# A change to a kernel

A Trainium2 kernel in Tile. Each change is traced through the code before it is run; then its result is given, and at the end why.

## The inputs

From the reference program:

~~~python
kernel_name = 'mk_adj_preln_d4_adj_64_105c52'
~~~

The reference program's inputs, by name, type and shape:

~~~text
x: float32 [3327, 64]
adj: float32 [3327, 3327]
L0_gnn_att_W: float32 [128, 1]
L0_gnn_att_b: float32 [1]
L1_gnn_weight: float32 [64, 64]
L1_gnn_bias: float32 [64]
L2_gnn_W_gat: float32 [64, 64]
L2_gnn_a_gat: float32 [128, 1]
L2_gnn_w_ih_e: float32 [192, 128]
L2_gnn_w_hh_e: float32 [192, 64]
L2_gnn_b_ih_e: float32 [192]
L2_gnn_b_hh_e: float32 [192]
L2_gnn_w_ih_n: float32 [192, 64]
L2_gnn_w_hh_n: float32 [192, 64]
L2_gnn_b_ih_n: float32 [192]
L2_gnn_b_hh_n: float32 [192]
L3_gnn_r: float32 [1]
L3_gnn_w_att: float32 [128, 1]
L3_gnn_b_att: float32 [1]
~~~

## The kernel

This version passes the check below. Parts that the changes do not touch are left out, as marked.

~~~python
import math
from contextlib import ExitStack
import concourse.bass as bass
import concourse.tile as tile
from concourse import mybir
from concourse.masks import make_identity
from concourse._compat import with_exitstack
F32 = mybir.dt.float32
BF = mybir.dt.bfloat16
F8 = mybir.dt.float8e4
AF = mybir.ActivationFunctionType
OP = mybir.AluOpType
AX = mybir.AxisListType
PSUM = bass.MemoryType.PSUM
N = 3327
P = 128
T = 26
NP = T * P
D = 64
BK = 416
LN2 = math.log(2.0)
MIN_NORM = 1e-15
CLIP = 1.0 - 1e-7
LN_EPS = 1e-5
G0, G1, G2, G3 = -0.3851200397, -1.4315723663, 0.0289761757, 1.8129648238
X2_MIN = 22.0
ARTANH_CLIP = 0.5 * math.log((2.0 - 2.0 ** -23) * 2.0 ** 23)
@with_exitstack
def tile_gnn4(ctx: ExitStack, tc: tile.TileContext, x, adjT, att0, b0, w1, bias1, w_gat, a_gat,
              wih_e, whh_e, bih_e, bhh_e, wih_n, whh_n, bih_n, bhh_n, r3, att3, b3, out):
    nc = tc.nc
    V, G, A, PE = nc.vector, nc.gpsimd, nc.scalar, nc.tensor
    const = ctx.enter_context(tc.tile_pool(name="const", bufs=1))
    ident = const.tile([P, P], F32, name="ident")
    make_identity(nc, ident)
    offdiag = const.tile([P, P], F32, name="offdiag")
    V.tensor_scalar(offdiag, ident, -1.0, 1.0, op0=OP.mult, op1=OP.add)
    ones_bf = const.tile([P, P], BF, name="ones_bf")
    V.memset(ones_bf, 1.0)
    def column(value, name):
        t = const.tile([P, 1], F32, name=name)
        V.memset(t, value)
        return t
    one_c = column(1.0, "one_c")
    tiny_c = column(1e-19, "tiny_c")
    nodes = const.tile([P, T], F32, name="nodes")
    V.memset(nodes, 1.0)
    G.affine_select(out=nodes, in_=nodes, pattern=[[-P, T]], compare_op=OP.is_gt, fill=0.0,
                    base=N, channel_multiplier=-1)
    k_c = column(1.0 - 2.0 * G1, "k_c")
    shift_c = column(G2 - G1, "shift_c")
    X = const.tile([P, T, D], F32, name="X")
    X2 = X.rearrange("p (h t) d -> p h t d", h=2)
    dcol = const.tile([P, T], F32, name="dcol")
# ... lines 55 to 57 left out
    diag = const.tile([P, NP], BF, name="diag")
    G.tensor_tensor(diag.rearrange("p (t i) -> p t i", t=T), ident[:, None, :].to_broadcast([P, T, P]),
                    dcol[:, :, None].to_broadcast([P, T, P]), op=OP.mult)
    def wide(t, n=D):
        return t[:, :, None].to_broadcast([P, T, n])
    def bcast_rows(dram, n=1):
        return bass.AP(tensor=dram.tensor, offset=dram.offset, ap=[[0, P], [1, n]])
    def sqrt_(pool, src, name):
        s0 = pool.tile(list(src.shape), F32, name=name)
        rc = pool.tile(list(src.shape), F32, name=name + "_r")
        A.activation(s0, src, AF.Sqrt)
        V.reciprocal(rc, s0)
        V.tensor_mul(rc, rc, src)
        V.tensor_add(s0, s0, rc)
        V.tensor_scalar(s0, s0, 0.5, None, op0=OP.mult)
        return s0
    def norm_relu(pool, h, dst=None):
        s = pool.tile([P, T], F32, name="ln_s")
        V.reduce_sum(s, X, axis=AX.X)
        V.tensor_scalar(s, s, 1.0 / D, None, op0=OP.mult)
        V.tensor_sub(h, X, wide(s))
        sq = pool.tile([P, T, D], F32, name="ln_sq")
        V.tensor_mul(sq, h, h)
        v = pool.tile([P, T], F32, name="ln_v")
        V.reduce_sum(v, sq, axis=AX.X)
        V.tensor_scalar(v, v, 1.0 / D, LN_EPS, op0=OP.mult, op1=OP.add)
        sd = sqrt_(pool, v, "ln_sd")
        V.reciprocal(sd, sd)
        V.tensor_mul(h, h, wide(sd))
        if dst is not None:
            h = h.rearrange("p (o k) d -> p o k d", o=2)
        V.tensor_scalar(h if dst is None else dst, h, 0.0, None, op0=OP.max)
    def to_columns(psum, dst, src, rows, post=None):
        for t0 in range(0, T, 4):
            n = min(4, T - t0)
            pt = psum.tile([P, 4 * P], F32, name="pt")
            for k in range(n):
                PE.transpose(pt[:rows, k * P:(k + 1) * P], src[:, t0 + k, :], ident)
            A.activation(dst[:, t0 * P:(t0 + n) * P], pt[:rows, :n * P], AF.Copy)
    def to_rows(psum, src, rows, use):
        per = 512 // rows
        for t0 in range(0, T, per):
            n = min(per, T - t0)
            pt = psum.tile([P, 512], F32, name="pt")
            for k in range(n):
                PE.transpose(pt[:, k * rows:(k + 1) * rows], src[:, (t0 + k) * P:(t0 + k + 1) * P],
                             ident[:rows, :rows])
            use(t0, n, pt[:, :n * rows].rearrange("p (t d) -> p t d", d=rows))
    def split3(pool, src, name):
        shape = list(src.shape)
        rest = pool.tile(shape, F32, name=name + "_rest")
        parts = []
        for k in range(3):
            part = pool.tile(shape, BF, name=f"{name}_{k}")
            V.tensor_copy(part, src if k == 0 else rest)
            if k < 2:
                V.tensor_sub(rest, src if k == 0 else rest, part)
            parts.append(part)
        return parts
    def drop_diagonal(a, b, c0, w):
        lo, hi = max(b * P, c0), min((b + 1) * P, c0 + w)
        if lo < hi:
            s = a[:, lo - c0:hi - c0]
            G.tensor_tensor(s, s, offdiag[:, lo - b * P:hi - b * P], op=OP.mult,
                            **({"saturate": False} if a.dtype == F8 else {}))
    def move(tp, hs, x2, m, s, q, r, min_norm2, um, maxn2, isqc):
        def dot(a, b_, name):
            prod = tp.tile([P, T, D], F32, name="prod", bufs=2)
            V.tensor_mul(prod, a, b_)
            o = tp.tile([P, T], F32, name=name)
            V.reduce_sum(o, prod, axis=AX.X)
            return o
        def axpby(a, xx, b_, yy, name):
            o = tp.tile([P, T, D], F32, name=name)
            o2 = tp.tile([P, T, D], F32, name="prod", bufs=2)
            V.tensor_mul(o, xx, wide(a))
            V.tensor_mul(o2, yy, wide(b_))
            V.tensor_add(o, o, o2)
            return o
        ca = dot(hs, m, "ca")
        V.scalar_tensor_tensor(ca, ca, 2.0, s, op0=OP.mult, op1=OP.subtract)
        if q is not None:
            V.tensor_sub(ca, ca, q)
        bx = tp.tile([P, T], F32, name="bx")
        V.tensor_scalar(bx, x2, -1.0, 1.0, op0=OP.mult, op1=OP.add)
        vv = axpby(ca, hs, bx, m, "vv")
        f = tp.tile([P, T], F32, name="f")
        V.tensor_scalar(f, bx, MIN_NORM, None, op0=OP.max)
        th = tp.tile([P, T], F32, name="th")
        if r is None:
            V.tensor_mul(vv, vv, wide(f))
            p2 = dot(vv, vv, "p2")
            by = tp.tile([P, T], F32, name="by")
            V.tensor_scalar(by, p2, -1.0, 1.0, op0=OP.mult, op1=OP.add)
            g = tp.tile([P, T], F32, name="g")
            V.tensor_scalar(g, by, MIN_NORM, None, op0=OP.max)
            V.reciprocal(g, g)
            t = tp.tile([P, T], F32, name="t")
# ... lines 156 to 163 left out
            second = tp.tile([P, T, D], F32, name="second")
# ... lines 165 to 179 left out
        V.tensor_scalar(xy, xy, 2.0, 1.0, op0=OP.mult, op1=OP.add)
        a1 = tp.tile([P, T], F32, name="a1")
# ... lines 182 to 185 left out
        V.tensor_scalar(y2, y2, MIN_NORM, None, op0=OP.max)
# ... lines 187 to 189 left out
        V.tensor_scalar(n2, n2, maxn2, None, op0=OP.max)
# ... lines 191 to 197 left out
    def hyperbolic_series(att, b_att, r, min_norm, min_norm2, ok, masks=None):
        W = 512
        NF = 12
        with ExitStack() as st:
            pers = st.enter_context(tc.tile_pool(name="hs", bufs=1))
            rows = pers.tile([P, T, D + 1], F32, name="rows")
            hs = pers.tile([P, T, D], F32, name="hs")
            x2 = pers.tile([P, T], F32, name="x2")
            ia = pers.tile([P, T], F32, name="ia")
            XT = pers.tile([P, NP], F32, name="XT")
            ET = pers.tile([D, NP], BF, name="ET")
            FT = pers.tile([D, NP], BF, name="FT")
            pick = pers.tile([NF, P], BF, name="pick")
            right = pers.tile([P, T], F32, name="right")
            M = pers.tile([P, T, D + 1], F32, name="M")
            root = pers.tile([P, T], F32, name="root")
            maxn2 = pers.tile([P, 1], F32, name="maxn2")
            um = pers.tile([P, 1], F32, name="um")
            isqc = pers.tile([P, 1], F32, name="isqc")
            with tc.tile_pool(name="hsp", bufs=1) as tp, tc.tile_pool(name="hsps", bufs=2, space=PSUM) as ps:
                wlr = tp.tile([P, 2, D], F32, name="wlr")
                nc.sync.dma_start(wlr, bcast_rows(att, 2 * D).rearrange("p (k d) -> p k d", k=2))
                bcol = tp.tile([P, 1], F32, name="bcol")
                nc.scalar.dma_start(bcol, bcast_rows(b_att))
                E = tp.tile([P, T, D], F32, name="E")
                F = tp.tile([P, T, D], F32, name="F")
                G.memset(E, 0.0)
                G.memset(F, 0.0)
                pick32 = tp.tile([NF, P], F32, name="pick32")
# ... lines 227 to 230 left out
                def both(t, k, n):
                    return t.rearrange("p t (g c) -> p t g c", g=2)[:, :, :, k:k + n]
                def twice(t):
                    return t[:, :, None, :].to_broadcast([P, T, 2, t.shape[-1]])
                def parts3(x_, name):
                    o = tp.tile([P, T, 3], F32, name=name)
                    lo = tp.tile([P, T], F32, name=name + "_r")
                    pb = tp.tile([P, T], BF, name=name + "_b")
                    for k in range(3):
                        V.tensor_copy(pb, x_ if k == 0 else lo)
                        V.tensor_copy(o[:, :, k], pb)
                        if k < 2:
                            V.tensor_sub(lo, x_ if k == 0 else lo, o[:, :, k])
                    return o
                H = tp.tile([P, T, D], F32, name="H")
                norm_relu(tp, H)
                sq = tp.tile([P, T, D], F32, name="ln_sq")
# ... lines 248 to 253 left out
                else:
                    cc = tp.tile([P, 1], F32, name="cc")
# ... lines 256 to 264 left out
                good = tp.tile([P, T], F32, name="good")
# ... lines 266 to 269 left out
                ia2 = tp.tile([P, T], F32, name="ia2")
# ... lines 271 to 274 left out
                for t0 in range(0, T, 4):
                    n = min(4, T - t0)
                    pt = ps.tile([P, 4 * P], F32, name="pt")
# ... lines 278 to 293 left out
                z = tp.tile([P, T], F32, name="z")
                V.reciprocal(z, root)
                V.tensor_scalar(z, z, ARTANH_CLIP, None, op0=OP.mult)
                left = tp.tile([P, T], F32, name="left")
                for k, o in ((0, left), (1, right)):
                    sq = tp.tile([P, T, D], F32, name="ln_sq")
# ... lines 300 to 307 left out
            with tc.tile_pool(name="hsw", bufs=2) as wk, tc.tile_pool(name="hsps", bufs=3, space=PSUM) as ps, \
                    tc.tile_pool(name="hsacc", bufs=2, space=PSUM) as pa, \
# ... lines 310 to 312 left out
                K = len(tiles)
                acc, leftB, adjs, sigs, Ls, ys, later = {}, {}, {}, {}, {}, {}, {}
                def load(k):
                    c0, n, b2 = tiles[k]
                    adjs[k] = wk.tile([P, 2, W], F32, name="adj", bufs=4)[:, :, :n]
                    nc.sync.dma_start(adjs[k], adjT[2 * b2 * P:(2 * b2 + 2) * P, c0:c0 + n]
                                      .rearrange("(s p) i -> p s i", p=P))
                def left_of(k):
                    c0, n, b2 = tiles[k]
                    acc[c0] = pa.tile([P, W], F32, name="acc")
                    PE.matmul(acc[c0][:, :n], pick, FT[:NF, c0:c0 + n], start=True, stop=True)
                    leftB[c0] = wk.tile([P, W], F32, name="leftB")
                    V.tensor_copy(leftB[c0][:, :n], acc[c0][:, :n])
                def sigmoid(k):
                    c0, n, b2 = tiles[k]
                    sig = sigs[k] = wk.tile([P, 2, W], F32, name="sig", bufs=5)[:, :, :n]
# ... lines 329 to 338 left out
                def products(k):
                    c0, n, b2 = tiles[k]
                    L = Ls[k] = ps.tile([P, 2, W], F32, name="L")[:, :, :n]
                    blocks = [slice((2 * b2 + s) * P, (2 * b2 + s + 1) * P) for s in range(2)]
                    for s in range(2):
                        q = slice(s * D, (s + 1) * D)
                        PE.matmul(L[:, s, :], XT[q, blocks[s]], XT[q, c0:c0 + n], start=True, stop=False)
                    for s in range(2):
                        e = slice(s * 32, s * 32 + 9)
                        PE.matmul(L[:, s, :], ET[e, blocks[s]], FT[e, c0:c0 + n], start=False, stop=True)
                def square(k):
                    c0, n, b2 = tiles[k]
                    ys[k] = wk.tile([P, 2, W], F32, name="y")[:, :, :n]
                    A.activation(ys[k], Ls[k], AF.Square, scale=-0.5, bias=shift_c)
                def weights(k):
                    L, y, sig = Ls.pop(k), ys.pop(k), sigs[k]
                    V.scalar_tensor_tensor(L, y, G3, L, op0=OP.add, op1=OP.mult)
                    V.tensor_mul(sig, L, sig)
                def sums(k):
                    c0, n, b2 = tiles[k]
                    w = sigs.pop(k)
                    for s in range(2):
                        b = 2 * b2 + s
                        PE.matmul(acc[c0][:D + 1, :n], rows[:, b, :], w[:, s, :], start=b == 0, stop=b == T - 1)
                    if b2 == T // 2 - 1:
                        later[k + 2] = lambda: out_of(k, c0, n)
                def out_of(k, c0, n):
                    a = wk.tile([D + 1, W], F32, name="sum")
                    A.activation(a[:, :n], acc[c0][:D + 1, :n], AF.Copy)
                    later[k + 4] = lambda: back(k, c0, n, a)
                def back(k, c0, n, a):
                    for i in range(n // P):
                        PE.transpose(acc[c0][:, i * (D + 1):(i + 1) * (D + 1)], a[:, i * P:(i + 1) * P],
                                     ident[:D + 1, :D + 1])
                    later[k + 5] = lambda: to_m(c0, n)
                def to_m(c0, n):
                    t0, nt = c0 // P, n // P
                    A.activation(M[:, t0:t0 + nt, :], acc[c0][:, :nt * (D + 1)].rearrange(
                        "p (t d) -> p t d", d=D + 1), AF.Copy)
# ... lines 378 to 397 left out
            with tc.tile_pool(name="hse", bufs=1) as tp:
                def new(name):
                    return tp.tile([P, T], F32, name=name)
                def mul(name, a, b):
                    o = new(name)
                    V.tensor_mul(o, a, b)
                    return o
                def dot(a, b, name):
                    prod = tp.tile([P, T, D], F32, name="prod", bufs=2)
                    V.tensor_mul(prod, a, b)
                    o = new(name)
                    V.reduce_sum(o, prod, axis=AX.X)
                    return o
# ... lines 411 to 497 left out
                for a, b in ((hs, ah), (Mx, am)):
                    prod = tp.tile([P, T, D], F32, name="prod", bufs=2)
                    V.tensor_mul(prod, a, wide(b))
                    V.tensor_add(X, X, prod)
    def hyperbolic(att, b_att, r, min_norm, min_norm2):
        W = 2 * BK
        with ExitStack() as st:
            pers = st.enter_context(tc.tile_pool(name="hy", bufs=1))
            rows = pers.tile([P, T, D + 2], F32, name="rows")
            LdT = pers.tile([D + 2, NP], F32, name="LdT")
            L2T = pers.tile([D + 2, NP], F32, name="L2T")
            RT = pers.tile([D + 2, NP], F32, name="RT")
            leftB = pers.tile([P, NP], F32, name="leftB")
            accT = pers.tile([D + 2, NP], F32, name="accT")
            right = pers.tile([P, T], F32, name="right")
            floor = pers.tile([P, 1], F32, name="floor")
            um = pers.tile([P, 1], F32, name="um")
            maxn2 = pers.tile([P, 1], F32, name="maxn2")
            lns = pers.tile([P, 1], F32, name="lns")
            lnb = pers.tile([P, 1], F32, name="lnb")
# ... lines 518 to 520 left out
            with tc.tile_pool(name="hyp", bufs=1) as tp, tc.tile_pool(name="hyps", bufs=2, space=PSUM) as ps:
                w_l = tp.tile([D, 1], F32, name="w_l")
                w_r = tp.tile([D, 1], F32, name="w_r")
                nc.sync.dma_start(w_l, att[:D])
                nc.sync.dma_start(w_r, att[D:])
                bcol = tp.tile([P, 1], F32, name="bcol")
                nc.scalar.dma_start(bcol, bcast_rows(b_att))
                w_lb = tp.tile([D, P], F32, name="w_lb")
                V.tensor_copy(w_lb, w_l.to_broadcast([D, P]))
                H = tp.tile([P, T, D], F32, name="H")
                norm_relu(tp, H)
                sq = tp.tile([P, T, D], F32, name="sq")
# ... lines 533 to 541 left out
                else:
                    cc = tp.tile([P, 1], F32, name="cc")
# ... lines 544 to 547 left out
                    isqc = pers.tile([P, 1], F32, name="isqc")
# ... lines 549 to 560 left out
                rows2 = tp.tile([P, T, D + 2], F32, name="rows2")
# ... lines 562 to 564 left out
                z = tp.tile([P, T], F32, name="z")
                V.tensor_scalar(z, x2, floor, None, op0=OP.max)
                z = sqrt_(tp, z, "zs")
                zc = tp.tile([P, T], F32, name="zc")
                v = tp.tile([P, T], F32, name="zv")
                lu = tp.tile([P, T], F32, name="zlu")
                lv = tp.tile([P, T], F32, name="zlv")
# ... lines 572 to 581 left out
                xt = tp.tile([P, T, D], F32, name="xt")
# ... lines 583 to 585 left out
                sc = tp.tile([D + 2, 1], F32, name="sc")
# ... lines 587 to 589 left out
                xtT = tp.tile([D, NP], F32, name="xtT")
                to_columns(ps, xtT, xt, D)
                for k in range(NP // BK):
                    pl = ps.tile([P, BK], F32, name="pl")
                    PE.matmul(pl, w_lb, xtT[:, k * BK:(k + 1) * BK], start=True, stop=True)
                    V.tensor_copy(leftB[:, k * BK:(k + 1) * BK], pl)
                pr = ps.tile([P, T], F32, name="pr")
# ... lines 597 to 599 left out
            with tc.tile_pool(name="hyadj", bufs=3) as ap, tc.tile_pool(name="hyw", bufs=2) as wk, \
                    tc.tile_pool(name="hyps", bufs=3, space=PSUM) as ps, \
                    tc.tile_pool(name="hyacc", bufs=1, space=PSUM) as pa, \
                    tc.manual_schedule(engines={mybir.EngineType.Activation}):
                for c in range(NP // W):
                    c0 = c * W
                    acc = [pa.tile([D + 2, BK], F32, name=f"acc{h}") for h in range(2)]
                    for b2 in range(T // 2):
                        adj = ap.tile([P, 2, W], F32, name="adj")
                        nc.sync.dma_start(adj, adjT[2 * b2 * P:(2 * b2 + 2) * P, c0:c0 + W]
                                          .rearrange("(s p) i -> p s i", p=P))
                        sig = wk.tile([P, 2, W], F32, name="sig")
# ... lines 612 to 619 left out
                        for s in range(2):
                            b = 2 * b2 + s
                            dm = wk.tile([P, W], F32, name="dm")
                            df = wk.tile([P, W], F32, name="df")
                            for h in range(2):
                                cs = slice(c0 + h * BK, c0 + (h + 1) * BK)
                                hc = slice(h * BK, (h + 1) * BK)
                                den = ps.tile([P, BK], F32, name="den")
                                PE.matmul(den, LdT[:, b * P:(b + 1) * P], RT[:, cs], start=True, stop=True)
                                dd = ps.tile([P, BK], F32, name="dd")
# ... lines 630 to 633 left out
                            p = wk.tile([P, W], F32, name="p")
                            G.tensor_tensor(p, dm, df, op=OP.mult)
                            y = wk.tile([P, W], F32, name="y")
                            A.activation(y, p, AF.Ln, bias=tiny_c, scale=lns)
                            A.activation(y, y, AF.Exp, bias=lnb, scale=-0.5)
                            q = wk.tile([P, W], F32, name="q")
# ... lines 640 to 642 left out
                            z = wk.tile([P, W], F32, name="z")
                            V.tensor_mul(z, df, y)
                            V.tensor_scalar(z, z, -0.5, CLIP, op0=OP.mult, op1=OP.min)
                            v = wk.tile([P, W], F32, name="v")
# ... lines 647 to 649 left out
                        for s, (y, z, v) in enumerate(pair):
                            b = 2 * b2 + s
                            lu = wk.tile([P, W], F32, name="lu")
                            lv = wk.tile([P, W], F32, name="lv")
# ... lines 654 to 660 left out
                            w = wk.tile([P, W], F32, name="w")
# ... lines 662 to 667 left out
            with tc.tile_pool(name="hye", bufs=1) as tp, tc.tile_pool(name="hyps", bufs=2, space=PSUM) as ps:
                M = tp.tile([P, T, D + 2], F32, name="M")
# ... lines 670 to 672 left out
    def decay_sum():
        W = 4 * BK
        K = 128.0
        with ExitStack() as st:
            pers = st.enter_context(tc.tile_pool(name="dc", bufs=1))
            outT = pers.tile([D, NP], F32, name="outT")
            after = pers.tile([P, P], BF, name="after")
            ebias = pers.tile([P, 1], F32, name="ebias")
            V.memset(ebias, -K * LN2)
            bias = pers.tile([D, 1], F32, name="bias")
            nc.scalar.dma_start(bias, bias1)
            with tc.tile_pool(name="dcp", bufs=1) as tp, tc.tile_pool(name="dcps", bufs=2, space=PSUM) as ps:
                tri = tp.tile([P, P], F32, name="tri")
# ... lines 686 to 689 left out
                wt = tp.tile([D, D], F32, name="wt")
                nc.sync.dma_start(wt, w1)
                H = tp.tile([P, T, D], F32, name="H")
                norm_relu(tp, H)
                hT = tp.tile([D, NP], F32, name="hT")
                to_columns(ps, hT, H, D)
                sup = tp.tile([P, T, D], F32, name="sup")
                for t0 in range(0, T, 8):
                    n = min(8, T - t0)
                    pp = ps.tile([P, 8, D], F32, name="pp")
# ... lines 700 to 704 left out
            with tc.tile_pool(name="dcadj", bufs=4) as ap, tc.tile_pool(name="dcw", bufs=3) as wk, \
                    tc.tile_pool(name="dcps", bufs=2, space=PSUM) as ps, \
                    tc.tile_pool(name="dcacc", bufs=1, space=PSUM) as pa:
                for c in range(NP // W):
                    c0 = c * W
                    acc = [pa.tile([D, BK], F32, name=f"acc{h}") for h in range(4)]
                    S = None
                    for b in range(T - 1, -1, -1):
                        adj = ap.tile([P, W], F32, name="adj")
                        nc.sync.dma_start(adj, adjT[b * P:(b + 1) * P, c0:c0 + W])
                        mask = wk.tile([P, W], BF, name="mask")
                        V.tensor_scalar(mask, adj, 0.0, None, op0=OP.not_equal)
                        for g in range(2):
                            rk = ps.tile([P, 2, 512], F32, name="rk")
# ... lines 719 to 723 left out
                            e = wk.tile([P, 2, BK], F32, name="e")
                            A.activation(e, rk[:, :, :BK], AF.Exp, scale=-LN2, bias=ebias)
                            w = wk.tile([P, 2, BK], BF, name="w")
# ... lines 727 to 731 left out
                        if b:
                            S2 = wk.tile([P, W], BF, name="S")
# ... lines 734 to 737 left out
                            S = S2
                    for h in range(4):
                        A.activation(outT[:, c0 + h * BK:c0 + (h + 1) * BK], acc[h], AF.Identity, bias=bias)
            with tc.tile_pool(name="dcps", bufs=2, space=PSUM) as ps:
                to_rows(ps, outT, D, lambda t0, n, src: V.tensor_add(
                    X[:, t0:t0 + n, :], X[:, t0:t0 + n, :], src))
    def signed_gat():
        W = 2 * BK
        with ExitStack() as st:
            pers = st.enter_context(tc.tile_pool(name="gt", bufs=1))
            H = pers.tile([P, T, D], F32, name="H")
            hT = pers.tile([D, NP], F32, name="hT")
            ns = pers.tile([P, NP], F32, name="ns")
            cnt = pers.tile([P, NP], F32, name="cnt")
            val = pers.tile([P, NP], F32, name="val")
            bd = pers.tile([P, P], F32, name="bd")
            wpm = pers.tile([P, D], F32, name="wpm")
            a12 = pers.tile([P, P], F32, name="a12")
            swap = pers.tile([P, P], F32, name="swap")
# ... lines 757 to 762 left out
            acol = pers.tile([P, 2], F32, name="acol")
# ... lines 764 to 771 left out
            for k, wi, wh, bi, bh, rows_ in (("e", wih_e, whh_e, bih_e, bhh_e, 2 * D),
                                             ("n", wih_n, whh_n, bih_n, bhh_n, D)):
                wit = pers.tile([rows_, 3 * D], F32, name="wi" + k)
                wht = pers.tile([D, 3 * D], F32, name="wh" + k)
                bit = pers.tile([D, 3], F32, name="bi" + k)
                bht = pers.tile([D, 3], F32, name="bh" + k)
                brz = pers.tile([D, 3], F32, name="bs" + k)
# ... lines 779 to 784 left out
            with tc.tile_pool(name="gtp", bufs=1) as tp, tc.tile_pool(name="gtps", bufs=2, space=PSUM) as ps:
# ... lines 786 to 788 left out
            with tc.tile_pool(name="gtadj", bufs=3) as ap, tc.tile_pool(name="gtw", bufs=3) as wk, \
                    tc.tile_pool(name="gtacc", bufs=1, space=PSUM) as pa:
                for c in range(NP // W):
                    c0 = c * W
                    pn, pc, pv = ([pa.tile([P, BK], F32, name=f"{n}{h}") for h in range(2)]
                                  for n in ("pn", "pc", "pv"))
                    for b in range(T):
                        adj = ap.tile([P, W], F32, name="adj")
# ... lines 797 to 799 left out
                        for k, (op, sign) in enumerate(((OP.is_gt, 1.0), (OP.is_lt, -1.0))):
                            mk = wk.tile([P, W], BF, name=f"mask{k}")
                            V.tensor_scalar(mk, adj, 0.0, None, op0=op)
                            masks.append(mk)
                            vl = wk.tile([P, W], F32, name=f"value{k}")
# ... lines 805 to 821 left out
            esT = pers.tile([D, NP], F32, name="esT")
            oT = pers.tile([D, NP], F32, name="oT")
            with tc.tile_pool(name="gte", bufs=2) as tp, tc.tile_pool(name="gtps", bufs=1, space=PSUM) as ps:
                for k in range(NP // BK):
                    cs = slice(k * BK, (k + 1) * BK)
                    def mm(lhsT, rhs, name, rows_=P):
                        o = ps.tile([rows_, BK], F32, name=name)
                        PE.matmul(o, lhsT, rhs, start=True, stop=True)
                        t = tp.tile([rows_, BK], F32, name=name + "_s")
                        A.activation(t, o, AF.Copy)
                        return t
# ... lines 833 to 837 left out
                    for e, cn in ((e1, c1), (e2, c2)):
                        V.scalar_tensor_tensor(e, e, 0.2, e, op0=OP.mult, op1=OP.max)
                        none = tp.tile([P, BK], F32, name="none")
                        V.tensor_scalar(none, cn, 0.5, -9000000000000000.0, op0=OP.is_lt, op1=OP.mult)
                        V.tensor_add(e, e, none)
                    mx = tp.tile([P, BK], F32, name="mx")
# ... lines 844 to 854 left out
                    po = ps.tile([D, BK], F32, name="po")
                    PE.matmul(po, wpm, e1, start=True, stop=True)
                    A.activation(esT[:, cs], po, AF.Copy)
            with tc.tile_pool(name="gte", bufs=2) as tp, tc.tile_pool(name="gtps", bufs=2, space=PSUM) as ps:
                for k in range(NP // BK):
                    cs = slice(k * BK, (k + 1) * BK)
                    outs = []
                    for g, xin in (("e", ns[:, cs]), ("n", esT[:, cs])):
# ... lines 863 to 865 left out
                        for i, nm in enumerate(("pr", "pz")):
                            pg = ps.tile([D, BK], F32, name=nm)
                            PE.matmul(pg, wit[:, i * D:(i + 1) * D], xin, start=True, stop=False)
                            PE.matmul(pg, wht[:, i * D:(i + 1) * D], hc, start=False, stop=True)
                            sg = tp.tile([D, BK], F32, name="s" + nm)
                            A.activation(sg, pg, AF.Sigmoid, bias=brz[:, i:i + 1])
                            gate.append(sg)
                        pi = ps.tile([D, BK], F32, name="pi")
                        PE.matmul(pi, wit[:, 2 * D:], xin, start=True, stop=True)
                        ph = ps.tile([D, BK], F32, name="ph")
                        PE.matmul(ph, wht[:, 2 * D:], hc, start=True, stop=True)
                        nn = tp.tile([D, BK], F32, name="nn")
# ... lines 878 to 880 left out
                        o = tp.tile([D, BK], F32, name="o" + g)
# ... lines 882 to 886 left out
            with tc.tile_pool(name="gte", bufs=2) as tp, tc.tile_pool(name="gtps", bufs=2, space=PSUM) as ps:
                def use(t0, n, src):
                    o = tp.tile([P, 8, D], F32, name="o")
                    V.tensor_mul(o[:, :n, :], src, dcol[:, t0:t0 + n, None].to_broadcast([P, n, D]))
                    V.tensor_add(X[:, t0:t0 + n, :], X[:, t0:t0 + n, :], o[:, :n, :])
                to_rows(ps, oT, D, use)
    def to_pairs(psum, dst, src):
        for t0 in range(0, T // 2, 4):
            n = min(4, T // 2 - t0)
            pt = psum.tile([P, 4 * P], F32, name="pt")
            for k in range(n):
                t = t0 + k
                PE.transpose(pt[:, k * P:(k + 1) * P], src[:, t, :, :].rearrange("p o d -> p (o d)"), ident)
            A.activation(dst[:, t0 * P:(t0 + n) * P], pt[:, :n * P], AF.Copy)
    def from_pairs(psum, src, use, w=None):
        for t0 in range(0, T // 2, 4):
            n = min(4, T // 2 - t0)
            pt = psum.tile([P, 4, 2, D], F32, name="pt")
            for k in range(n):
                cs = slice((t0 + k) * P, (t0 + k + 1) * P)
                if w is None:
                    PE.transpose(pt[:, k, :, :], src[:, cs], ident)
                else:
                    PE.matmul(pt[:, k, :, :], src[:, cs], w, start=True, stop=True)
            use(t0, n, pt[:, :n, :, :].rearrange("p t h d -> p h t d"))
    CW = NP // 4
    LATE = range(3, 2 * T, 4)
    def quarters(k):
        c, b = k // T, T - 1 - k % T
        return adjT[b * P:(b + 1) * P, :].rearrange("p (o s i) -> p o s i", o=2, s=2)[:, :, c, :]
    def zeros_and_ones(same, adj, count):
        V.scalar_tensor_tensor(same, adj, 1.0, adj, op0=OP.is_equal, op1=OP.is_equal, accum_out=count)
    def gru_weights(pool):
        wg = pool.tile([P, P], F32, name="wg")
# ... lines 921 to 924 left out
        for wi, wh, bi, bh in ((wih_e, whh_e, bih_e, bhh_e), (wih_n, whh_n, bih_n, bhh_n)):
            g = len(gru)
            wt = pool.tile([P, 6, P], F32, name=f"gw{g}")
            G.memset(wt, 0.0)
            bt = pool.tile([P, 6], F32, name=f"gb{g}")
            brz = pool.tile([P, 3], F32, name=f"gs{g}")
# ... lines 931 to 939 left out
    def plain_decay(masks, zo, deg):
        K = 200.0
        steps = [(c, b) for c in range(2) for b in range(T - 1, -1, -1)]
        with ExitStack() as st:
            pers = st.enter_context(tc.tile_pool(name="pd", bufs=1))
            wk = st.enter_context(tc.tile_pool(name="pdw", bufs=3))
            outP = pers.tile([P, NP // 2], F32, name="outP")
            after = pers.tile([P, P], BF, name="after")
            rest = pers.tile([P, P], BF, name="rest")
            ebias = pers.tile([P, 1], F32, name="ebias")
            V.memset(ebias, -K * LN2)
            wt = pers.tile([P, P], F32, name="wt")
# ... lines 952 to 954 left out
            bias = pers.tile([P, D], F32, name="bias")
            nc.scalar.dma_start(bias, bcast_rows(bias1, D))
            adjs = {}
            def load(k):
                adjs[k] = wk.tile([P, 2, CW], F32, name="adj", bufs=4)
                nc.sync.dma_start(adjs[k], quarters(k))
            for k in range(4):
                load(k)
            with tc.tile_pool(name="pdp", bufs=1) as tp:
                tri = tp.tile([P, P], F32, name="tri")
                V.memset(tri, 1.0)
                G.affine_select(out=tri, in_=tri, pattern=[[-1, P]], compare_op=OP.is_gt, fill=0.0,
                                base=0, channel_multiplier=1)
                V.scalar_tensor_tensor(after, ident, -K, tri, op0=OP.mult, op1=OP.add)
                V.tensor_scalar(rest, after, -1.0, 1.0, op0=OP.mult, op1=OP.add)
                H = tp.tile([P, T, D], F32, name="H")
                norm_relu(tp, H)
                parts = split3(pers, H, "h3")
                G.tensor_tensor(X, X, bias[:, None, :].to_broadcast([P, T, D]), op=OP.add)
            with tc.tile_pool(name="pdacc", bufs=1, space=PSUM) as pa, tc.manual_schedule(
                    engines={mybir.EngineType.Activation, mybir.EngineType.DVE, mybir.EngineType.PE}):
# ... lines 976 to 978 left out
                def cols(k, o, h):
                    c, b = steps[k]
                    m = masks[b // 2].rearrange("p q (o s i) -> p q o s i", o=2, s=2)[:, b % 2, o, c, :]
                    return m[:, h * BK:(h + 1) * BK]
                def make_mask(k):
                    c, b = steps[k]
                    adj = adjs.pop(k)
                    mask = masks[b // 2].rearrange("p q (o s i) -> p q o s i", o=2, s=2)[:, b % 2, :, c, :]
                    V.tensor_scalar(mask, adj, 1.0, None, op0=OP.is_equal, saturate=False)
                    if k not in LATE:
                        same = wk.tile([P, 2, CW], BF, name="same", bufs=1)
                        zeros_and_ones(same, adj, zo[:, k:k + 1])
                def counts(k, o, w):
                    for h in range(2):
                        PE.matmul(cnt[o][:, h, :BK], w, cols(k, o, h), start=w is after and steps[k][1] == T - 1,
                                  stop=True, skip_group_check=True)
                def weights(k, o):
                    if o == 0:
                        ws[k] = wk.tile([P, 2, 2, BK], BF, name="w")
                    A.activation(ws[k][:, o, :, :], cnt[o][:, :, :BK], AF.Exp, scale=-LN2, bias=ebias)
                def sums(k):
                    c, b = steps[k]
                    w = ws.pop(k)
                    if b == T - 1:
                        for h in range(2):
                            acc[h] = pa.tile([P, BK], F32, name=f"acc{h}", bufs=2)
                    for h in range(2):
                        for i in range(3):
                            for o in range(2):
                                PE.matmul(acc[h][o * D:(o + 1) * D, :], parts[i][:, b, :], w[:, o, h, :],
                                          start=b == T - 1 and i == 0, stop=b == 0 and i == 2)
                def degrees(c, o):
                    q = slice(o * D, (o + 1) * D)
                    A.activation(deg[q, c * CW:(c + 1) * CW].rearrange("p (h i) -> p h i", h=2),
                                 cnt[o][q, :, :BK], AF.Copy)
                def out_of(c):
                    for h in range(2):
                        A.activation(outP[:, c * CW + h * BK:c * CW + (h + 1) * BK], acc[h], AF.Copy)
                K_ = len(steps)
                for o in range(2):
                    cnt[o] = pa.tile([P, 2, 512], F32, name=f"cnt{o}")
                for k in range(-2, K_ + 1):
                    c, b = steps[min(max(k, 0), K_ - 1)]
                    if 0 <= k < K_:
                        counts(k, 0, after)
                        weights(k, 0)
# ... lines 1025 to 1031 left out
                    if 0 <= k - 1 < K_:
                        sums(k - 1)
                        if steps[k - 1][1] == 0:
                            out_of(steps[k - 1][0])
                    if 0 <= k < K_:
                        counts(k, 0, rest)
                        if b == 0:
                            degrees(c, 0)
                    if 0 <= k + 2 < K_:
                        make_mask(k + 2)
                        if k + 6 < K_:
                            load(k + 6)
                for b in range(T):
                    drop_diagonal(masks[b // 2][:, b % 2, :], b, 0, NP)
            with tc.tile_pool(name="pdps", bufs=2, space=PSUM) as ps:
                from_pairs(ps, outP, lambda t0, n, src: V.tensor_add(
                    X2[:, :, t0:t0 + n, :], X2[:, :, t0:t0 + n, :], src), wt)
    def plain_gat(masks, zo, deg, wg, gru):
        HP = NP // 2
        C = HP // BK
        C2 = T // 2
        with ExitStack() as st:
            pers = st.enter_context(tc.tile_pool(name="pg", bufs=1))
            H = pers.tile([P, T // 2, 2, D], F32, name="H")
            hP = pers.tile([P, HP], F32, name="hP")
            xs = [pers.tile([P, HP], F32, name=f"x{i}") for i in range(2)]
            oP = pers.tile([P, HP], F32, name="oP")
            with tc.tile_pool(name="pgp", bufs=1) as tp, tc.tile_pool(name="pgps", bufs=2, space=PSUM) as ps:
                norm_relu(tp, tp.tile([P, T, D], F32, name="hn"), H.rearrange("p k o d -> p o k d"))
                to_pairs(ps, hP, H)
                parts = split3(pers, H, "h3")
            with tc.tile_pool(name="pgacc", bufs=1, space=PSUM) as pa, tc.tile_pool(name="pgl", bufs=2) as wk:
                late = []
                for k in LATE:
                    late.append(wk.tile([P, 2, CW], F32, name="adj"))
                    nc.sync.dma_start(late[-1], quarters(k))
                few = wk.tile([P, HP], BF, name="few", bufs=1)
                V.tensor_scalar(few, deg, 100.0, None, op0=OP.is_le)
                V.reduce_sum(zo[:, 2 * T:2 * T + 1], few, axis=AX.X)
                acc = [pa.tile([P, BK], F32, name=f"acc{k}") for k in range(C)]
                for k in range(C):
                    cs = slice(k * BK, (k + 1) * BK)
                    dg = pa.tile([P, BK], F32, name="dg", bufs=2)
                    for o in range(2):
                        PE.matmul(dg[o * D:(o + 1) * D, :], ones_bf[:, :D],
                                  diag[:, o * HP + k * BK:o * HP + (k + 1) * BK], start=True, stop=True)
                    V.tensor_sub(deg[:, cs], deg[:, cs], dg)
                    V.tensor_scalar(deg[:, cs], deg[:, cs], 1.0, None, op0=OP.max)
                    V.reciprocal(deg[:, cs], deg[:, cs])
                for b in range(T):
                    mask = masks[b // 2][:, b % 2, :]
                    for i, w in enumerate([p[:, b % C2, b // C2, :] for p in parts]):
                        for k in range(C):
                            for o in range(2):
                                PE.matmul(acc[k][o * D:(o + 1) * D, :], w,
                                          mask[:, o * HP + k * BK:o * HP + (k + 1) * BK],
                                          start=b == 0 and i == 0, stop=b == T - 1 and i == 2)
                    if b % 2 == 1 and b // 2 < len(LATE):
                        same = wk.tile([P, 2, CW], BF, name="same", bufs=1)
                        zeros_and_ones(same, late[b // 2], zo[:, LATE[b // 2]:LATE[b // 2] + 1])
                for k in range(C):
                    A.activation(xs[0][:, k * BK:(k + 1) * BK], acc[k], AF.Copy)
            with tc.tile_pool(name="pge", bufs=2) as tp, tc.tile_pool(name="pgps", bufs=2, space=PSUM) as ps:
                for k in range(C):
                    cs = slice(k * BK, (k + 1) * BK)
                    V.tensor_mul(deg[:, cs], deg[:, cs], xs[0][:, cs])
                    pe = ps.tile([P, BK], F32, name="pr")
                    PE.matmul(pe, wg, deg[:, cs], start=True, stop=True)
                    A.activation(xs[1][:, cs], pe, AF.Copy)
                for g in range(2):
                    wt, bt, brz = gru[g]
                    for k in range(C):
# ... lines 1104 to 1106 left out
                        for i, nm in enumerate(("pr", "pz")):
                            pg = ps.tile([P, BK], F32, name=nm)
                            PE.matmul(pg, wt[:, 3 + i, :], h_, start=True, stop=False)
                            PE.matmul(pg, wt[:, i, :], x_, start=False, stop=True)
                            sg = tp.tile([P, BK], F32, name="s" + nm)
                            A.activation(sg, pg, AF.Sigmoid, bias=brz[:, i:i + 1])
                            gate.append(sg)
                        ph = ps.tile([P, BK], F32, name="ph")
                        PE.matmul(ph, wt[:, 5, :], h_, start=True, stop=True)
                        pi = ps.tile([P, BK], F32, name="pi")
                        PE.matmul(pi, wt[:, 2, :], x_, start=True, stop=True)
                        nn = tp.tile([P, BK], F32, name="nn")
# ... lines 1119 to 1121 left out
                        o = tp.tile([P, BK], F32, name="o")
# ... lines 1123 to 1129 left out
            with tc.tile_pool(name="pge", bufs=2) as tp, tc.tile_pool(name="pgps", bufs=2, space=PSUM) as ps:
                d2 = dcol.rearrange("p (h t) -> p h t", h=2)
                def use(t0, n, src):
                    o = tp.tile([P, 2, 4, D], F32, name="o")
                    V.tensor_mul(o[:, :, :n, :], src, d2[:, :, t0:t0 + n, None].to_broadcast([P, 2, n, D]))
                    V.tensor_add(X2[:, :, t0:t0 + n, :], X2[:, :, t0:t0 + n, :], o[:, :, :n, :])
                from_pairs(ps, oP, use)
    def load():
        nc.sync.dma_start(X, x.rearrange("(t p) d -> p t d", p=P))
    def store():
        nc.sync.dma_start(out.rearrange("(t p) d -> p t d", p=P), X)
    ok = const.tile([P, 3], F32, name="ok")
    load()
    hyperbolic_series(att0, b0, None, 1e-15, 1e-30, ok[:, 0:1])
    with tc.tile_pool(name="masks", bufs=1) as mp:
        masks = [mp.tile([P, 2, NP], F8, name=f"mask{k}") for k in range(T // 2)]
        with tc.tile_pool(name="middle", bufs=1) as pool:
            zo = pool.tile([P, 2 * T + 1], F32, name="zo")
            deg = pool.tile([P, NP // 2], F32, name="deg")
# ... lines 1149 to 1155 left out
    bad = const.tile([1, 1], F32, name="bad")
    badi = const.tile([1, 1], mybir.dt.int32, name="badi")
    with tc.tile_pool(name="okps", bufs=1, space=PSUM) as ps:
        po = ps.tile([1, 3], F32, name="po")
        PE.matmul(po, one_c, ok, start=True, stop=True)
        V.reduce_sum(bad, po, axis=AX.X)
    V.tensor_scalar(bad, bad, 2.0 * N + P, None, op0=OP.not_equal)
    V.tensor_copy(badi, bad)
    with tc.If(nc.values_load(badi, min_val=0, max_val=1,
                              skip_runtime_bounds_check_because="the outcome of a comparison") > 0):
# ... lines 1166 to 1171 left out
def kernel(x, adj, L0_gnn_att_W, L0_gnn_att_b, L1_gnn_weight, L1_gnn_bias, L2_gnn_W_gat, L2_gnn_a_gat,
# ... lines 1173 to 1177 left out
    def arr(a):
        return np.asarray(a)
# ... lines 1180 to 1183 left out
    def bias3(b):
        return arr(b).reshape(3, D).T
# ... lines 1186 to 1193 left out
    for i, a in enumerate(given):
        a = np.ascontiguousarray(a)
        arrays[f"in_{i}"] = a
        args.append(nc.dram_tensor(f"in_{i}", a.shape, mybir.dt.from_np(a.dtype), kind="ExternalInput").ap())
    args.append(nc.dram_tensor("out_0", (NP, D), F32, kind="ExternalOutput").ap())
# ... lines 1199 to 1203 left out
~~~

## The check

Each version is built for the chip and then run in the instruction-level simulator with its race detector on. The run must end, and the outputs must be finite and agree with the reference within bounds. A version can fail by a data race, a semaphore race, a deadlock, NaN or inf, wrong values, a read of memory that it has not written, or a refusal by the build. The simulator fills memory that was never written with NaN and refuses most reads of bytes that still belong to an earlier tile. Tile gives a tile its slot at its first write; tiles of one tag take their slots in the order in which the code first writes them, while other ready work may be reordered; a deadlock over slots is found when the kernel is built.

## Change 1, to the kernel above

~~~diff
--- before.py
+++ after.py
@@ -43,6 +43,7 @@
         return t
     one_c = column(1.0, "one_c")
     tiny_c = column(1e-19, "tiny_c")
+    spare = const.tile([P, 1], F32, name="spare")
     nodes = const.tile([P, T], F32, name="nodes")
     V.memset(nodes, 1.0)
     G.affine_select(out=nodes, in_=nodes, pattern=[[-P, T]], compare_op=OP.is_gt, fill=0.0,
@@ -71,6 +72,8 @@
         V.tensor_add(s0, s0, rc)
         V.tensor_scalar(s0, s0, 0.5, None, op0=OP.mult)
         return s0
+    def table_of(f):
+        A.activation(spare, one_c, f)
     def norm_relu(pool, h, dst=None):
         s = pool.tile([P, T], F32, name="ln_s")
         V.reduce_sum(s, X, axis=AX.X)
@@ -960,19 +963,16 @@
                 nc.sync.dma_start(adjs[k], quarters(k))
             for k in range(4):
                 load(k)
-            with tc.tile_pool(name="pdp", bufs=1) as tp:
+            with tc.tile_pool(name="pdc", bufs=1) as tp:
                 tri = tp.tile([P, P], F32, name="tri")
                 V.memset(tri, 1.0)
                 G.affine_select(out=tri, in_=tri, pattern=[[-1, P]], compare_op=OP.is_gt, fill=0.0,
                                 base=0, channel_multiplier=1)
                 V.scalar_tensor_tensor(after, ident, -K, tri, op0=OP.mult, op1=OP.add)
                 V.tensor_scalar(rest, after, -1.0, 1.0, op0=OP.mult, op1=OP.add)
-                H = tp.tile([P, T, D], F32, name="H")
-                norm_relu(tp, H)
-                parts = split3(pers, H, "h3")
-                G.tensor_tensor(X, X, bias[:, None, :].to_broadcast([P, T, D]), op=OP.add)
             with tc.tile_pool(name="pdacc", bufs=1, space=PSUM) as pa, tc.manual_schedule(
-                    engines={mybir.EngineType.Activation, mybir.EngineType.DVE, mybir.EngineType.PE}):
+                    engines={mybir.EngineType.Activation, mybir.EngineType.DVE, mybir.EngineType.PE,
+                             mybir.EngineType.Pool}):
                 cnt = {}
                 acc = {}
                 ws = {}
@@ -1015,9 +1015,16 @@
                     for h in range(2):
                         A.activation(outP[:, c * CW + h * BK:c * CW + (h + 1) * BK], acc[h], AF.Copy)
                 K_ = len(steps)
+                make_mask(0)
+                make_mask(1)
+                with tc.tile_pool(name="pdp", bufs=1) as tp:
+                    H = tp.tile([P, T, D], F32, name="H")
+                    norm_relu(tp, H)
+                    table_of(AF.Exp)
+                    parts = split3(pers, H, "h3")
                 for o in range(2):
                     cnt[o] = pa.tile([P, 2, 512], F32, name=f"cnt{o}")
-                for k in range(-2, K_ + 1):
+                for k in range(K_ + 2):
                     c, b = steps[min(max(k, 0), K_ - 1)]
                     if 0 <= k < K_:
                         counts(k, 0, after)
@@ -1037,12 +1044,16 @@
                         counts(k, 0, rest)
                         if b == 0:
                             degrees(c, 0)
-                    if 0 <= k + 2 < K_:
+                    if k + 2 < K_:
                         make_mask(k + 2)
-                        if k + 6 < K_:
-                            load(k + 6)
-                for b in range(T):
-                    drop_diagonal(masks[b // 2][:, b % 2, :], b, 0, NP)
+                        if k + 4 < K_:
+                            load(k + 4)
+                    if k == T // 2:
+                        G.tensor_tensor(X, X, bias[:, None, :].to_broadcast([P, T, D]), op=OP.add)
+                    if k - 2 >= T:
+                        b = steps[k - 2][1]
+                        drop_diagonal(masks[b // 2][:, b % 2, :], b, 0, NP)
+                table_of(AF.Sqrt)
             with tc.tile_pool(name="pdps", bufs=2, space=PSUM) as ps:
                 from_pairs(ps, outP, lambda t0, n, src: V.tensor_add(
                     X2[:, :, t0:t0 + n, :], X2[:, :, t0:t0 + n, :], src), wt)
@@ -1065,27 +1076,29 @@
                 for k in LATE:
                     late.append(wk.tile([P, 2, CW], F32, name="adj"))
                     nc.sync.dma_start(late[-1], quarters(k))
-                few = wk.tile([P, HP], BF, name="few", bufs=1)
-                V.tensor_scalar(few, deg, 100.0, None, op0=OP.is_le)
-                V.reduce_sum(zo[:, 2 * T:2 * T + 1], few, axis=AX.X)
                 acc = [pa.tile([P, BK], F32, name=f"acc{k}") for k in range(C)]
+                dg = [pa.tile([P, BK], F32, name=f"dg{k}") for k in range(C)]
                 for k in range(C):
-                    cs = slice(k * BK, (k + 1) * BK)
-                    dg = pa.tile([P, BK], F32, name="dg", bufs=2)
                     for o in range(2):
-                        PE.matmul(dg[o * D:(o + 1) * D, :], ones_bf[:, :D],
+                        PE.matmul(dg[k][o * D:(o + 1) * D, :], ones_bf[:, :D],
                                   diag[:, o * HP + k * BK:o * HP + (k + 1) * BK], start=True, stop=True)
-                    V.tensor_sub(deg[:, cs], deg[:, cs], dg)
-                    V.tensor_scalar(deg[:, cs], deg[:, cs], 1.0, None, op0=OP.max)
-                    V.reciprocal(deg[:, cs], deg[:, cs])
-                for b in range(T):
+                for b in range(T - 1, -1, -1):
                     mask = masks[b // 2][:, b % 2, :]
                     for i, w in enumerate([p[:, b % C2, b // C2, :] for p in parts]):
                         for k in range(C):
                             for o in range(2):
                                 PE.matmul(acc[k][o * D:(o + 1) * D, :], w,
                                           mask[:, o * HP + k * BK:o * HP + (k + 1) * BK],
-                                          start=b == 0 and i == 0, stop=b == T - 1 and i == 2)
+                                          start=b == T - 1 and i == 0, stop=b == 0 and i == 2)
+                    if b == T - 4:
+                        few = wk.tile([P, HP], BF, name="few", bufs=1)
+                        V.tensor_scalar(few, deg, 100.0, None, op0=OP.is_le)
+                        V.reduce_sum(zo[:, 2 * T:2 * T + 1], few, axis=AX.X)
+                        for k in range(C):
+                            cs = slice(k * BK, (k + 1) * BK)
+                            V.tensor_sub(deg[:, cs], deg[:, cs], dg[k])
+                            V.tensor_scalar(deg[:, cs], deg[:, cs], 1.0, None, op0=OP.max)
+                            V.reciprocal(deg[:, cs], deg[:, cs])
                     if b % 2 == 1 and b // 2 < len(LATE):
                         same = wk.tile([P, 2, CW], BF, name="same", bufs=1)
                         zeros_and_ones(same, late[b // 2], zo[:, LATE[b // 2]:LATE[b // 2] + 1])
~~~

### Trace

1. The hunks, in order.
 - Hunk 1: a new `spare` `[P,1]` F32 tile in `const`, 4 bytes a partition.
 - Hunk 2: `table_of(f)`, an activation from `one_c` into `spare`.
 - Hunk 3: the pool for `tri` becomes `pdc`; `H`, `norm_relu`, `split3` and the bias add leave it; Pool joins the manually scheduled engines.
 - Hunk 4: `make_mask(0)` and `make_mask(1)`, then pool `pdp` with `H`, the norm, the Exp table and the split; the loop becomes `range(K_ + 2)`.
 - Hunk 5: loads become `load(k + 4)`; the bias add sits at k == 13; `drop_diagonal` runs inside the loop; `table_of(AF.Sqrt)` ends it.
 - Hunk 6: in `plain_gat`, `dg` becomes four tags; the b loop runs downwards; the `few` and `deg` work moves to b == 22; the `late` and `same` lines stay.

2. Does `spare` have a legal writer and no unwritten reader? `A.activation(spare, one_c, f)` reads `one_c`, which is memset in `column`. ScalarE reads and writes SBUF. Sqrt and Exp of 1.0 are finite. Nothing printed reads `spare`. Two writes to it are both on ScalarE, and Tile records the dependency. This closes.

3. Do loads still precede each mask? T = 26, so `steps` has K_ = 52 entries.
 - Before the loop, loads 0 to 3 are issued, and `make_mask(0)` and `make_mask(1)` pop entries 0 and 1.
 - k = 0: `make_mask(2)` pops 2, then `load(4)`. k = 1: `make_mask(3)`, then `load(5)`. k = 2: `make_mask(4)`, present since k = 0.
 - k = 26: `make_mask(28)` uses the load made at k = 24.
 - k = 47: `load(51)`. k = 49: `make_mask(51)`. k = 50 and later: no call.
 The `adj` tag has four slots. Load 4 takes the slot of load 0, whose readers in `make_mask(0)` come earlier in DVE order. Load 51 takes that of 47, read by `make_mask(47)` at k = 45; 47 is in LATE, so only the mask instruction reads it. There is no cycle here.

4. Does the loop index run off `steps`? At k = 52 and k = 53 the line `steps[min(max(k, 0), K_ - 1)]` clamps. `sums(k - 1)` is guarded by `0 <= k - 1 < K_`, so it runs last at k = 52 and skips at 53. Lines 1025 to 1031 are left out, so their guards cannot be seen; the old loop already reached k = 52. `drop_diagonal` begins at k = 28 with `steps[26]`, b = 25, and ends at k = 53 with `steps[51]`, b = 0. All 26 blocks are covered.

5. Can `drop_diagonal` clear a mask before its counts have read it? At k = 28 it alters block 25. Its c = 0 columns were consumed by steps 0; its c = 1 columns by step 26, whose `counts(26, 0, rest)` is traced at k = 26. The hidden part probably holds the o = 1 counts, which are not judged. The GpSimd write follows those PE reads in trace order, and Tile adds the wait. The statement that reassigns `b` in the loop body is after all printed uses of that trip's b. This closes.

6. Does the moved norm see the right X? `norm_relu(tp, H)` now precedes the G add at k == 13, as before it preceded the add. The old order was norm, split, add; the new add still comes after the norm's reads, and X is next updated in `from_pairs` after the loop. `bias` is loaded by DMA before either. `parts` is assigned before the first `sums`. H's tags in `pdp` are new tiles with writers before readers. With DVE in manual order, `same` of step 0 is a one-slot tile written and released before that of step 1. No wait points backwards.

7. PSUM in `plain_gat`: HP = 1664, C = 1664 / 416 = 4. `acc0` to `acc3` and `dg0` to `dg3` are 1664 bytes each, padded to a bank, one slot each: 8 banks. The `pgps` pool of the preparation closes before `pgacc` opens, and `pge`'s PSUM pool opens after it. The total equals the 8 banks, so it fits. The old form used 4 + 2.

8. Accumulation flags: b starts at 25, with `start=b == T - 1 and i == 0`, and stops at b = 0, i = 2. The o halves write partitions 0-63 and 64-127, thus different quadrants, so the second start does not clear the first's bits, by the Trainium skill's PSUM page. `few` reads `deg` at b = 22 before the subtraction, and `dg[k]` was written before the loop. `deg` is first multiplied in the later pool. Values close.

9. Now the late tiles. LATE = range(3, 52, 4) has 13 members. The writes are:
 `late.append(wk.tile([P, 2, CW], F32, name="adj"))`
 `nc.sync.dma_start(late[-1], quarters(k))`
 in pool `pgl` with `bufs=2`. First writes go in order: late[0], late[1], then late[2] once late[0] or late[1] is released, up to late[12]. The readers are `zeros_and_ones(same, late[b // 2], ...)`. Does the reversed loop still release them in that order?
 - First odd trip, b = 25: reads late[12].
 - b = 23: late[11]. A middle trip, b = 13: late[6].
 - Last, b = 1: late[0].
 Before the change b = 1 came first and read late[0], so release order matched write order. Now it is exactly reversed.

10. Could the scheduler escape by running the b = 1 count early, since `plain_gat` prints no manual schedule? That instruction writes a `same` tile, declared with `bufs=1`. Tiles of one tag are first written in code order, so the `same` of b = 1 is thirteenth, after the `same` of b = 25. The first write of the b = 25 `same` is the very instruction that reads late[12]. The chain is:
 - count at b = 25 waits for the DMA into late[12];
 - that DMA waits, through the tag order, for late[2] to be written;
 - late[2] waits for late[0] or late[1] to be released, which needs the count at b = 1 or b = 3;
 - both counts wait, through the tag order of `same`, behind the count at b = 25.
 The cycle is closed on every schedule. Two `adj` slots hold only late[0] and late[1], neither of which any of the first eleven counts reads.

11. Could the left-out lines widen the slots? Left-out lines of `plain_gat` are 1104 to 1106, 1119 to 1121 and 1123 to 1129, all after this pool closes. The `adj` and `same` lines are printed in full.

12. Weighing: the edits in `plain_decay` close on the printed lines, and the PSUM total fits exactly. The slot cycle in `plain_gat` is certain and does not depend on timing. It is met when slots are assigned at build, before any value is computed. The forecast is a deadlock over the two `adj` slots of `pgl`, closed by the tag order of `same`.

Verdict before the run: it deadlocks (chance of passing: 3 in 100).

### Result

The version deadlocked.

~~~text
DeadlockException: Deadlock detected!
Tile adj_3824 (needed by I-3825, InstDMACopy from kernel.py::1078) is waiting for a slot of tag 'adj' (without tag= or offset=, a tile's tag is its name) of pool 'pgl' (bufs=2); all of that tag's slots are held by adj_3820, adj_3822.
Tile pr_4599 (needed by I-4600, InstMatmult from kernel.py::1122) is waiting for a slot of tag 'pr' (without tag= or offset=, a tile's tag is its name) of pool 'pgps' (bufs=2); all of that tag's slots are held by pr_4555, pr_4577.
Tile pz_4604 (needed by I-4605, InstMatmult from kernel.py::1122) is waiting for a slot of tag 'pz' (without tag= or offset=, a tile's tag is its name) of pool 'pgps' (bufs=2); all of that tag's slots are held by pz_4560, pz_4582.
Tile ph_4609 (needed by I-4610, InstMatmult from kernel.py::1128) is waiting for a slot of tag 'ph' (without tag= or offset=, a tile's tag is its name) of pool 'pgps' (bufs=2); all of that tag's slots are held by ph_4565, ph_4587.
Tile pi_4611 (needed by I-4612, InstMatmult from kernel.py::1130) is waiting for a slot of tag 'pi' (without tag= or offset=, a tile's tag is its name) of pool 'pgps' (bufs=2); all of that tag's slots are held by pi_4567, pi_4589.
If the tiles on a line above must be live at the same time, raise bufs= for their tag or give some of them another tag.
  line 1212, in kernel: with tile.TileContext(nc) as tc:
~~~

## Trying a fix

Steps 9 and 10 found it: adj_3820 and adj_3822 are late[0] and late[1], filling the two slots of pgl, and adj_3824 is late[2]. The pr, pz, ph and pi lines name later tiles in plain_gat, likely held up behind this cycle.

~~~diff
--- before.py
+++ after.py
@@ -1074,7 +1074,7 @@
             with tc.tile_pool(name="pgacc", bufs=1, space=PSUM) as pa, tc.tile_pool(name="pgl", bufs=2) as wk:
                 late = []
-                for k in LATE:
-                    late.append(wk.tile([P, 2, CW], F32, name="adj"))
-                    nc.sync.dma_start(late[-1], quarters(k))
+                for k in reversed(LATE):
+                    late.insert(0, wk.tile([P, 2, CW], F32, name="adj"))
+                    nc.sync.dma_start(late[0], quarters(k))
                 acc = [pa.tile([P, BK], F32, name=f"acc{k}") for k in range(C)]
                 dg = [pa.tile([P, BK], F32, name=f"dg{k}") for k in range(C)]
~~~

The DMAs now write late[12] first and late[0] last, the order in which the downward loop reads them. Inserting at the front keeps late[j] paired with LATE[j], so each count reaches its own column of zo. Slot counts and space are unchanged. The remaining risk is a race or wrong value in the rearranged plain_decay, or in a left-out line, which the build failure hid; the printed order gives no sign of one. Chance of passing: 90 in 100.

The patched version passed the check.

The run confirms that loading `late` in descending order removes the deadlock, and that the moved work in `plain_decay` and the four `dg` tiles pass beside it; no run tested those hunks alone, and the patched version was not run on a chip. The patch cures the fault for the check. It adds no wait by design and gives up no part of the change. That the later product tiles were held up behind the cycle was a guess, marked as likely; the pass agrees with it.

## Why change 1 failed

The deciding rule is that tiles of one tag are first written in code order, and that a slot is reused only after the last reader of the tile that holds it. The write order and the slot at first write come from the check's description; the message shows the wait for release, since it names a tile that waits for slots that earlier tiles hold. Before the change the rising b protected these lines: late[0] was read at b = 1, so tiles were released in the order in which they were loaded.

On a chip. The build stops while the instructions are being ordered, so no program exists and nothing reaches a chip.

The trace in hindsight. The trace's verdict was right. Step 9 decided it by setting load order against read order, and step 10 closed the escape through the `same` tag. Step 5 leaned on a guess, "The hidden part probably holds the o = 1 counts", and step 4 left the guards of the omitted lines open. The patched version keeps those edits and passes, which eases both doubts for the simulator. The trace did not foresee the `pr`, `pz`, `ph` and `pi` lines, and no second fault showed.

To carry over. When a loop's direction is reversed, compare the order in which it reads tiles prefetched under one tag with the order in which they were loaded, against that tag's `bufs`. Check also whether a scratch tag, written by each reader, stops the scheduler from taking the readers in another order, as the tag order of `same` does here.
